# A change to a kernel

A Trainium2 kernel in Tile for eight cores. Each change is traced through the code before it is run; then its result is given, and at the end why.

## The inputs

From the reference program:

~~~python
kernel_name = 'mk_sandwich_d1_jaxref_r8_fd0450'
~~~

The reference program's inputs, by name, type and shape, before any split over the cores:

~~~text
L0_attn_hidden_states: bfloat16 [2, 512, 512]
L0_attn_in_proj_w: bfloat16 [18560, 512]
L0_attn_conv_w: bfloat16 [10240, 1, 4]
L0_attn_conv_b: bfloat16 [10240]
L0_attn_dt_bias: bfloat16 [128]
L0_attn_D: bfloat16 [128]
L0_attn_norm_w: bfloat16 [8192]
L0_attn_out_proj_w: bfloat16 [512, 8192]
L0_ffn_w1: bfloat16 [1376, 512]
L0_ffn_w3: bfloat16 [1376, 512]
L0_ffn_w2: bfloat16 [512, 1376]
L0_ffn_lora_A1: bfloat16 [16, 512]
L0_ffn_lora_B1: bfloat16 [1376, 16]
L0_ffn_lora_A3: bfloat16 [16, 512]
L0_ffn_lora_B3: bfloat16 [1376, 16]
L0_ffn_lora_A2: bfloat16 [16, 1376]
L0_ffn_lora_B2: bfloat16 [512, 16]
~~~

## The kernel

This version passes the check below.

~~~python
import concourse.bass as bass
from concourse import mybir
from concourse.kernels.custom_comms.mesh import tile_mesh_allgather_device, tile_mesh_alltoall_device
BF = mybir.dt.bfloat16
F32 = mybir.dt.float32
I32 = mybir.dt.int32
ALU = mybir.AluOpType
ACT = mybir.ActivationFunctionType
ALL8 = ("core_a", "core_b", "hbm")
GROUPS = [list(range(8))]
EPS = 1e-5
def input_shard_spec():
    return {
        "L0_attn_dt_bias": (ALL8,),
        "L0_attn_D": (ALL8,),
        "L0_attn_norm_w": (ALL8,),
        "L0_attn_out_proj_w": (None, ALL8),
    }
def kernel(tc, ins, outs):
    with tc.manual_schedule():
        body(tc, ins, outs)
def body(tc, ins, outs):
    nc = tc.nc
    V, S, G, PE, SP = nc.vector, nc.scalar, nc.gpsimd, nc.tensor, nc.sync
    hs = ins["L0_attn_hidden_states"].rearrange("b s d -> (b s) d")
    win = ins["L0_attn_in_proj_w"]
    convw = ins["L0_attn_conv_w"].rearrange("c o k -> c (o k)")
    convb = ins["L0_attn_conv_b"]
    wo = ins["L0_attn_out_proj_w"]
    w1, w3, w2 = ins["L0_ffn_w1"], ins["L0_ffn_w3"], ins["L0_ffn_w2"]
    out = outs[0].rearrange("b s d -> (b s) d")
    pid_sp = SP.partition_id()
    pid_g = G.partition_id()
    pid_v = V.partition_id()
    with tc.sbuf_pool(name="con", bufs=1) as con, tc.sbuf_pool(name="wk", bufs=2) as wk, \
            tc.psum_pool(name="ps", bufs=1) as ps:
        def bank(shape, dt=F32):
            return ps.tile(shape, dt, name="bk", tag="bk", bufs=8)
        def h2k(shape, dt=BF, name="h2"):
            return wk.tile(shape, dt, name=name, tag="h2", bufs=8)
        S.preload_act_table_set("natural_log_exp_and_others")
        xr = con.tile([128, 8, 512], BF, name="xr", tag="xr")
        hs_t = hs.rearrange("(t p) d -> p t d", p=128)
        for i in range(4):
            (SP if i < 2 else S).dma_start(out=xr[:, 2 * i:2 * i + 2, :], in_=hs_t[:, 2 * i:2 * i + 2, :])
        ident = con.tile([128, 128], BF, name="ident")
        tri = con.tile([128, 128], BF, name="tri")
        tri32 = con.tile([128, 128], F32, name="tri32")
        trigt = con.tile([128, 128], BF, name="trigt")
        ones32 = con.tile([128, 128], F32, name="ones32")
        iot = con.tile([128, 128], I32, name="iot")
        V.memset(ident[:], 1.0)
        V.memset(tri[:], 1.0)
        V.memset(trigt[:], 1.0)
        V.memset(ones32[:], 1.0)
        eps_t = con.tile([128, 1], F32, name="eps_t")
        V.memset(eps_t[:], EPS)
        nh = con.tile([128, 1], F32, name="nh")
        V.memset(nh[:], -0.5)
        G.affine_select(out=ident[:], in_=ident[:], pattern=[[-1, 128]], compare_op=ALU.is_equal, fill=0.0, base=0, channel_multiplier=1)
        G.affine_select(out=tri[:], in_=tri[:], pattern=[[1, 128]], compare_op=ALU.is_ge, fill=0.0, base=0, channel_multiplier=-1)
        G.affine_select(out=trigt[:], in_=trigt[:], pattern=[[-1, 128]], compare_op=ALU.is_ge, fill=0.0, base=-1, channel_multiplier=1)
        G.iota(iot[:], pattern=[[1, 128]], base=1, channel_multiplier=0)
        V.tensor_copy(tri32[:], tri[:])
        aneg = con.tile([128, 16], F32, name="aneg")
        V.tensor_scalar(aneg[:], iot[:, bass.ds(pid_v * 16, 16)], -1.0, None, op0=ALU.mult)
        wdt = con.tile([128, 4, 16], BF, name="wdt")
        wbc = con.tile([128, 2, 4, 128], BF, name="wbc")
        wx = con.tile([128, 2, 4, 512], BF, name="wx", tag="wx")
        wg = con.tile([128, 2, 4, 512], BF, name="wg", tag="wg")
        woT = con.tile([128, 8, 512], BF, name="woT")
        w1T = con.tile([128, 4, 1376], BF, name="w1T")
        w3T = con.tile([128, 4, 1376], BF, name="w3T")
        w2T = con.tile([128, 11, 512], BF, name="w2T")
        a1s = con.tile([128, 4, 16], BF, name="a1s")
        a3s = con.tile([128, 4, 16], BF, name="a3s")
        a2s = con.tile([128, 11, 16], BF, name="a2s")
        cw = con.tile([128, 10, 4], BF, name="cw")
        cb = con.tile([128, 10], BF, name="cb")
        dtb = con.tile([128, 16], BF, name="dtb")
        dd = con.tile([128, 16], BF, name="dd")
        nw = con.tile([128, 8], BF, name="nw")
        bcat = con.tile([128, 11, 32], BF, name="bcat")
        b2s = con.tile([128, 4, 16], BF, name="b2s")
        x_own = [con.tile([64, 512], BF, name="x_own%d" % b) for b in range(2)]
        TR = SP.dma_start_transpose
        with nc.allow_non_contiguous_dma(reason="small params"):
            G.dma_start(out=cw[:, 0:8, :], in_=convw[bass.ds(pid_g * 1024, 1024), :].rearrange("(c p) k -> p c k", p=128))
            G.dma_start(out=cw[:, 8, :], in_=convw[bass.ds(pid_g * 128 + 8192, 128), :])
            G.dma_start(out=cw[:, 9, :], in_=convw[bass.ds(pid_g * 128 + 9216, 128), :])
            G.dma_start(out=cb[:, 0:8], in_=convb[bass.ds(pid_g * 1024, 1024)].rearrange("(c p) -> p c", p=128))
            G.dma_start(out=cb[:, 8:9], in_=convb[bass.ds(pid_g * 128 + 8192, 128)].unsqueeze(1))
            G.dma_start(out=cb[:, 9:10], in_=convb[bass.ds(pid_g * 128 + 9216, 128)].unsqueeze(1))
            TR(out=wdt[:], in_=win[bass.ds(pid_sp * 16 + 18432, 16), :])
            SP.dma_start(out=dtb[:], in_=ins["L0_attn_dt_bias"][:].unsqueeze(0).to_broadcast([128, 16]))
            TR(out=wbc[:, 0], in_=win[bass.ds(pid_sp * 128 + 16384, 128), :])
            TR(out=wbc[:, 1], in_=win[bass.ds(pid_sp * 128 + 17408, 128), :])
            for i in range(2):
                TR(out=wx[:, i], in_=win[bass.ds(pid_sp * 1024 + 8192 + 512 * i, 512), :])
            for i in range(2):
                TR(out=wg[:, i], in_=win[bass.ds(pid_sp * 1024 + 512 * i, 512), :])
            SP.dma_start(out=dd[:], in_=ins["L0_attn_D"][:].unsqueeze(0).to_broadcast([128, 16]))
            SP.dma_start(out=nw[:], in_=ins["L0_attn_norm_w"].rearrange("(k p) -> p k", p=128))
            TR(out=woT[:], in_=wo[:])
            TR(out=w1T[:], in_=w1[:])
            TR(out=w3T[:], in_=w3[:])
            TR(out=w2T[:, 0:10, :], in_=w2[:, 0:1280])
            TR(out=w2T[:, 10:11, :], in_=w2[:, 1248:1376])
            TR(out=a1s[:], in_=ins["L0_ffn_lora_A1"][:])
            TR(out=a3s[:], in_=ins["L0_ffn_lora_A3"][:])
            TR(out=a2s[:, 0:10, :], in_=ins["L0_ffn_lora_A2"][:, 0:1280])
            TR(out=a2s[:, 10:11, :], in_=ins["L0_ffn_lora_A2"][:, 1248:1376])
            for o, nm in ((0, "L0_ffn_lora_B1"), (16, "L0_ffn_lora_B3")):
                SP.dma_start(out=bcat[:, 0:10, o:o + 16], in_=ins[nm][0:1280, :].rearrange("(j p) r -> p j r", p=128))
                SP.dma_start(out=bcat[:, 10, o:o + 16], in_=ins[nm][1248:1376, :])
            SP.dma_start(out=b2s[:], in_=ins["L0_ffn_lora_B2"].rearrange("(j p) r -> p j r", p=128))
            for b in range(2):
                for c in range(4):
                    SP.dma_start(out=x_own[b][16 * c:16 * c + 16, :], in_=hs[bass.ds(pid_sp * 16 + (b * 512 + c * 128), 16), :])
        hT = con.tile([128, 4, 1024], BF, name="hT")
        def ln_pair(i):
            mv = wk.tile([128, 2, 2], F32, name="mvp")
            for j in range(2):
                st = wk.tile([128, 6], F32, name="st")
                V.bn_stats(st[:], xr[:, 2 * i + j, :])
                V.bn_aggr(mv[:, j, :], st[:])
            rs = wk.tile([128, 2], F32, name="rsp")
            S.activation(rs[:], mv[:, :, 1], ACT.Ln, bias=eps_t[:])
            S.activation(rs[:], rs[:], ACT.Exp, scale=-0.5)
            for j in range(2):
                t = 2 * i + j
                xn = h2k([128, 512], name="xn")
                V.tensor_scalar(xn[:], xr[:, t, :], mv[:, j, 0:1], rs[:, j:j + 1], op0=ALU.subtract, op1=ALU.mult)
                pt = bank([128, 4, 128], BF)
                for k in range(4):
                    PE.transpose(pt[:, k, :], xn[:, k * 128:(k + 1) * 128], ident[:])
                S.copy(hT[:, :, t * 128:(t + 1) * 128], pt[:])
        dt = con.tile([128, 8, 16], F32, name="dt")
        dA = con.tile([128, 8, 16], F32, name="dA")
        ee = con.tile([128, 3, 8, 16], F32, name="ee")
        def dt_a(b):
            bs = slice(b * 4, b * 4 + 4)
            pdt = bank([128, 4, 16])
            for t in range(4):
                for k in range(4):
                    PE.matmul(pdt[:, t, :], lhsT=hT[:, k, (b * 4 + t) * 128:(b * 4 + t + 1) * 128], rhs=wdt[:, k, :], start=(k == 0), stop=(k == 3))
            z = wk.tile([128, 4, 16], F32, name="z")
            V.tensor_tensor(z[:], pdt[:], dtb[:].unsqueeze(1).to_broadcast([128, 4, 16]), op=ALU.add)
            az = wk.tile([128, 4, 16], F32, name="az")
            V.scalar_tensor_tensor(az[:], z[:], -1.0, z[:], op0=ALU.mult, op1=ALU.max)
            S.activation(az[:], az[:], ACT.Exp, scale=-1.0)
            S.activation(az[:], az[:], ACT.Ln, bias=1.0)
            V.scalar_tensor_tensor(dt[:, bs], z[:], 0.0, az[:], op0=ALU.max, op1=ALU.add)
            V.tensor_scalar(dt[:, bs], dt[:, bs], 0.001, 100.0, op0=ALU.max, op1=ALU.min)
            V.tensor_tensor(dA[:, bs], dt[:, bs], aneg[:].unsqueeze(1).to_broadcast([128, 4, 16]), op=ALU.mult)
        def dt_b(b):
            bs = slice(b * 4, b * 4 + 4)
            pcs = bank([128, 2, 64])
            dAf = dA[:, bs].rearrange("p t h -> p (t h)")
            PE.matmul(pcs[:, 0, :], lhsT=tri32[:], rhs=dAf, start=True, stop=True)
            PE.matmul(pcs[:, 1, :], lhsT=ones32[:], rhs=dAf, start=True, stop=True)
            cs = wk.tile([128, 2, 64], F32, name="cs")
            V.tensor_copy(cs[:], pcs[:])
            S.activation(ee[:, 0:2, bs], cs[:].rearrange("p a (t h) -> p a t h", h=16), ACT.Exp)
            dif = wk.tile([128, 4, 16], F32, name="dif")
            V.tensor_tensor(dif[:].rearrange("p t h -> p (t h)"), cs[:, 1, :], cs[:, 0, :], op=ALU.subtract)
            S.activation(ee[:, 2, bs], dif[:], ACT.Exp)
            V.tensor_tensor(ee[:, 2, bs], ee[:, 2, bs], dt[:, bs], op=ALU.mult)
        Rt, Lt = {}, {}
        def rmat(t, eng):
            for q in range(2):
                R = wk.tile([128, 8, 128], BF, name="R", bufs=3)
                Rt[t, q] = R
                if eng is V:
                    for h in range(8):
                        V.tensor_scalar(R[:, h, :], tri[:], dA[:, t, q * 8 + h:q * 8 + h + 1], None, op0=ALU.mult)
                else:
                    G.tensor_tensor(R[:], tri[:].unsqueeze(1).to_broadcast([128, 8, 128]),
                                    dA[:, t, q * 8:q * 8 + 8].unsqueeze(2).to_broadcast([128, 8, 128]), op=ALU.mult)
        def seg(t, q):
            if q == 0:
                Lt[t] = wk.tile([128, 16, 128], BF, name="L", bufs=5)
            pg = bank([128, 4, 128])
            PE.matmul(pg[:].rearrange("p h l -> p (h l)"), lhsT=trigt[:], rhs=Rt[t, q // 2][:, (q % 2) * 4:(q % 2) * 4 + 4, :], start=True, stop=True)
            S.activation(Lt[t][:, q * 4:q * 4 + 4, :], pg[:], ACT.Exp)
        acc = {}
        P4 = [con.tile([128, 516], BF, name="P%d" % i) for i in range(4)]
        pctr = [0]
        Pof = {}
        def proj(b, ct):
            pp = bank([128, 512])
            for k in range(4):
                w = wbc[:, ct - 8, k, :] if ct >= 8 else wx[:, ct // 4, k, (ct % 4) * 128:(ct % 4 + 1) * 128]
                PE.matmul(pp[:], lhsT=w, rhs=hT[:, k, b * 512:(b + 1) * 512], start=(k == 0), stop=(k == 3))
            P = P4[pctr[0] % 4]
            pctr[0] += 1
            S.copy(P[:, 4:516], pp[:])
            Pof[b, ct] = P
        def conv(b, ct):
            P = Pof[b, ct]
            if ct >= 8:
                if ct == 8:
                    acc[b, 'bc'] = wk.tile([128, 2, 512], BF, name="accbc", bufs=1)
                a = acc[b, 'bc'][:, ct - 8, :]
            else:
                acc[b, ct] = wk.tile([128, 512], BF, name="acc", bufs=9)
                a = acc[b, ct][:]
            V.tensor_scalar(a, P[:, 4:516], cwf[:, ct, 3:4], cbf[:, ct:ct + 1], op0=ALU.mult, op1=ALU.add)
            for k in range(3):
                tm = wk.tile([128, 512], BF, name="tm", bufs=2)
                V.tensor_scalar(tm[:], P[:, 1 + k:513 + k], cwf[:, ct, k:k + 1], None, op0=ALU.mult)
                V.tensor_tensor(a, a, tm[:], op=ALU.add)
        bcT, btok, xtok, sg = {}, {}, {}, {}
        def bc_silu(b):
            bcT[b] = wk.tile([128, 2, 512], BF, name="bcT")
            btok[b] = wk.tile([128, 4, 128], BF, name="btok")
            S.activation(bcT[b][:], acc[b, 'bc'][:], ACT.Silu)
            pt = bank([128, 4, 128], BF)
            for t in range(4):
                PE.transpose(pt[:, t, :], bcT[b][:, 0, t * 128:(t + 1) * 128], ident[:])
            V.tensor_copy(btok[b][:], pt[:])
        def xT(b, i):
            if i == 0:
                xtok[b] = con.tile([128, 4, 1024], BF, name="xtok%d" % b, tag=("xtok", "wx")[b])
            pt = bank([128, 4, 2, 128], BF)
            for j in range(2):
                for t in range(4):
                    PE.transpose(pt[:, t, j, :], acc[b, 2 * i + j][:, t * 128:(t + 1) * 128], ident[:])
            S.activation(xtok[b][:, :, i * 256:(i + 1) * 256], pt[:].rearrange("p t j c -> p t (j c)"), ACT.Silu)
        def gate(t, j):
            if j == 0:
                sg[t] = wk.tile([128, 1024], BF, name="sg", bufs=5)
            pp = bank([128, 512])
            for k in range(4):
                PE.matmul(pp[:], lhsT=hT[:, k, t * 128:(t + 1) * 128], rhs=wg[:, j, k, :], start=(k == 0), stop=(k == 3))
            S.activation(sg[t][:, j * 512:(j + 1) * 512], pp[:], ACT.Silu)
        DI = con.tile([128, 16, 128], BF, name="DI")
        def make_di():
            G.tensor_tensor(DI[:], ident[:].unsqueeze(1).to_broadcast([128, 16, 128]),
                            dd[:].unsqueeze(2).to_broadcast([128, 16, 128]), op=ALU.mult)
        xd, xw, tm2, prev, ygs, ygTs, sss = {}, {}, {}, {}, {}, {}, {}
        def s1(b, c):
            t = b * 4 + c
            tk = slice(c * 128, (c + 1) * 128)
            pcb = bank([128, 128])
            PE.matmul(pcb[:], lhsT=bcT[b][:, 0, tk], rhs=bcT[b][:, 1, tk], start=True, stop=True)
            cbm = wk.tile([128, 128], BF, name="cbm")
            V.tensor_tensor(cbm[:], pcb[:], tri[:], op=ALU.mult)
            V.tensor_tensor(Lt[t][:], Lt[t][:], cbm[:].unsqueeze(1).to_broadcast([128, 16, 128]), op=ALU.mult)
            xt = xtok[b][:, c, :].rearrange("p (h d) -> p h d", d=64)
            if c < 3:
                xw[t] = h2k([128, 16, 64], name="xw")
                G.tensor_tensor(xw[t][:], xt, ee[:, 2, t, :].unsqueeze(2).to_broadcast([128, 16, 64]), op=ALU.mult)
            xd[t] = h2k([128, 16, 64], name="xd")
            G.tensor_tensor(xd[t][:], xt, dt[:, t, :].unsqueeze(2).to_broadcast([128, 16, 64]), op=ALU.mult)
        def stt(b, c):
            t = b * 4 + c
            np_ = wk.tile([128, 1024], BF, name="prev", bufs=3)
            if c > 0:
                tm2 = h2k([128, 16, 64], name="tm2")
                G.tensor_tensor(tm2[:], prev[t - 1][:].rearrange("p (h d) -> p h d", d=64),
                                ee[:, 1, t, :].unsqueeze(2).to_broadcast([128, 16, 64]), op=ALU.mult)
                tm2f = tm2[:].rearrange("p h d -> p (h d)")
            xwf = xw[t][:].rearrange("p h d -> p (h d)")
            for j in range(2):
                sl = slice(j * 512, (j + 1) * 512)
                pst = bank([128, 512])
                PE.matmul(pst[:], lhsT=btok[b][:, c, :], rhs=xwf[:, sl], start=True, stop=True)
                if c == 0:
                    S.copy(np_[:, sl], pst[:])
                else:
                    V.tensor_tensor(np_[:, sl], pst[:], tm2f[:, sl], op=ALU.add)
            prev[t] = np_
        pys, pos = {}, {}
        def s2(b, c):
            t = b * 4 + c
            tk = slice(c * 128, (c + 1) * 128)
            for j in range(2):
                if c > 0:
                    po = bank([128, 512])
                    PE.matmul(po[:], lhsT=bcT[b][:, 1, tk], rhs=prev[t - 1][:, j * 512:(j + 1) * 512], start=True, stop=True)
                    pos[t, j] = po
            for j in range(2):
                py = bank([128, 512])
                for i in range(8):
                    h = j * 8 + i
                    o = py[:, i * 64:(i + 1) * 64]
                    PE.matmul(o, lhsT=DI[:, h, :], rhs=xtok[b][:, c, h * 64:(h + 1) * 64], start=True, stop=False)
                    PE.matmul(o, lhsT=Lt[t][:, h, :], rhs=xd[t][:, h, :], start=False, stop=True)
                pys[t, j] = py
        def s3(b, c):
            t = b * 4 + c
            yg = h2k([128, 1024], name="yg")
            ygs[t] = yg
            t1 = h2k([128, 16, 64], name="t1") if c > 0 else None
            for j in range(2):
                if c > 0:
                    V.tensor_tensor(t1[:, j * 8:j * 8 + 8, :], pos[t, j][:].rearrange("p (h d) -> p h d", d=64),
                                    ee[:, 0, t, j * 8:j * 8 + 8].unsqueeze(2).to_broadcast([128, 8, 64]), op=ALU.mult)
            for j in range(2):
                sl = slice(j * 512, (j + 1) * 512)
                if c > 0:
                    V.tensor_tensor(yg[:, sl], pys[t, j][:], t1[:, j * 8:j * 8 + 8, :].rearrange("p h d -> p (h d)"), op=ALU.add)
                else:
                    V.tensor_tensor(yg[:, sl], pys[t, j][:], sg[t][:, sl], op=ALU.mult)
            if c > 0:
                V.tensor_tensor(yg[:], yg[:], sg[t][:], op=ALU.mult)
        def s4(b, c):
            t = b * 4 + c
            yg = ygs[t]
            pt = bank([128, 8, 128], BF)
            for k in range(8):
                PE.transpose(pt[:, k, :], yg[:, k * 128:(k + 1) * 128], ident[:])
            sq = h2k([128, 1024], name="sq")
            ss = wk.tile([128, 1], F32, name="ss")
            S.activation(sq[:], yg[:], ACT.Square, accum_out=ss[:])
            ygT = h2k([128, 8, 128], name="ygT")
            ygTs[t] = ygT
            S.copy(ygT[:], pt[:])
            r1 = wk.tile([128, 1], F32, name="r1", bufs=3)
            sss[t] = r1
            V.tensor_scalar(r1[:], ss[:], 1.0 / 1024.0, EPS, op0=ALU.mult, op1=ALU.add)
            G.tensor_tensor(r1[:], r1[:], nh[:], op=ALU.pow)
        def s5(b, c):
            t = b * 4 + c
            pout = bank([128, 512])
            for k in range(8):
                PE.matmul(pout[:], lhsT=ygTs[t][:, k, :], rhs=woT[:, k, :], start=(k == 0), stop=(k == 7))
            part = wk.tile([128, 512], BF, name="part", bufs=2)
            S.activation(part[:], pout[:], ACT.Copy, scale=sss[t][:, 0:1])
            o = recv[64 * b + 16 * c:64 * b + 16 * c + 16]
            cc.remote_dma_broadcast_einops(o, part[:], remote_sem=cc.sems[b], rearrange="R (S p) f -> S p R f")
        aT = con.tile([128, 2, 4, 128], BF, name="aT")
        a2T = con.tile([128, 11, 128], BF, name="a2T")
        bT = con.tile([128, 1408], BF, name="bT")
        b2T = con.tile([128, 512], BF, name="b2T")
        def prep0():
            G.memset(aT[:], 0.0)
            G.memset(a2T[:], 0.0)
            G.memset(bT[:], 0.0)
            G.memset(b2T[:], 0.0)
        def prep1():
            for k in range(8):
                V.tensor_scalar(woT[:, k, :], woT[:, k, :], nwf[:, k:k + 1], None, op0=ALU.mult)
        def prep2():
            V.tensor_copy(aT[:, 0, :, 0:16], a1s[:])
            V.tensor_copy(aT[:, 1, :, 16:32], a3s[:])
            V.tensor_copy(a2T[:, :, 0:16], a2s[:])
            for j0 in range(0, 11, 6):
                n = min(6, 11 - j0)
                pt = bank([32, 6, 128], BF)
                for j in range(n):
                    PE.transpose(pt[:, j, :], bcat[:, j0 + j, :], ident[:])
                V.tensor_scalar(bT[0:32, j0 * 128:(j0 + n) * 128], pt[:, 0:n, :].rearrange("p j c -> p (j c)"), 2.0, None, op0=ALU.mult)
            pt = bank([16, 4, 128], BF)
            for j in range(4):
                PE.transpose(pt[:, j, :], b2s[:, j, :], ident[:])
            V.tensor_scalar(b2T[0:16, :], pt[:].rearrange("p j c -> p (j c)"), 2.0, None, op0=ALU.mult)
        F = {}
        def rstd_small(src):
            st = wk.tile([64, 6], F32, name="st6")
            V.bn_stats(st[:], src)
            mv = wk.tile([64, 2], F32, name="mv6")
            V.bn_aggr(mv[:], st[:])
            rs = wk.tile([64, 1], F32, name="rs6")
            V.tensor_scalar(rs[:], mv[:, 1:2], EPS, None, op0=ALU.add)
            G.tensor_tensor(rs[:], rs[:], nh[0:64], op=ALU.pow)
            return mv, rs
        def f0(b):
            cc.wait_inc(cc.sems[b], 64, acquire=[recv[64 * b:64 * b + 64]])
            po = bank([64, 512])
            for r in range(8):
                PE.matmul(po[:], lhsT=ident[64 * b:64 * b + 64, 64 * b:64 * b + 64], rhs=recv[64 * b:64 * b + 64, r, :], start=(r == 0), stop=(r == 7))
            mv, rs = rstd_small(po[:])
            x1 = wk.tile([64, 512], F32, name="x1")
            V.tensor_scalar(x1[:], po[:], mv[:, 0:1], rs[:, 0:1], op0=ALU.subtract, op1=ALU.mult)
            V.tensor_tensor(x1[:], x1[:], x_own[b][:], op=ALU.add)
            mv, rs = rstd_small(x1[:])
            hn = h2k([64, 512], name="hn")
            V.tensor_scalar(hn[:], x1[:], mv[:, 0:1], rs[:, 0:1], op0=ALU.subtract, op1=ALU.mult)
            F[b, 'x1'], F[b, 'hn'] = x1, hn
        def f1(b):
            pt = bank([128, 4, 64], BF)
            for k in range(4):
                PE.transpose(pt[:, k, :], F[b, 'hn'][:, k * 128:(k + 1) * 128], ident[0:64, 0:64])
            h2T = wk.tile([128, 4, 64], BF, name="h2T")
            V.tensor_copy(h2T[:], pt[:])
            pu = bank([128, 2, 64])
            for m in range(2):
                for k in range(4):
                    PE.matmul(pu[:, m, :], lhsT=aT[:, m, k, :], rhs=h2T[:, k, :], start=(k == 0), stop=(k == 3))
            u = wk.tile([128, 2, 64], BF, name="u")
            V.tensor_copy(u[:], pu[:])
            F[b, 'h2T'], F[b, 'u'] = h2T, u
        def f2(b, i):
            j0 = i * 4
            n = min(4, 11 - j0)
            h2T, u = F[b, 'h2T'], F[b, 'u']
            if i == 0:
                F[b, 'g'] = h2k([128, 11, 64], name="g")
            g = F[b, 'g']
            pf = bank([128, 2, 4, 64])
            for m, wT in ((0, w1T), (1, w3T)):
                for j in range(j0, j0 + n):
                    c0 = min(j * 128, 1248)
                    o = pf[:, m, j - j0, :]
                    for k in range(4):
                        PE.matmul(o, lhsT=wT[:, k, c0:c0 + 128], rhs=h2T[:, k, :], start=(k == 0), stop=False)
                    PE.matmul(o, lhsT=bT[:, j * 128:(j + 1) * 128], rhs=u[:, m, :], start=False, stop=True)
            sl = wk.tile([128, 4, 64], BF, name="sl")
            S.activation(sl[:, 0:n, :], pf[:, 0, 0:n, :], ACT.Silu)
            V.tensor_tensor(g[:, j0:j0 + n, :], pf[:, 1, 0:n, :], sl[:, 0:n, :], op=ALU.mult)
            if i == 2:
                V.memset(g[0:32, 10, :], 0.0)
        def f3(b):
            g = F[b, 'g']
            pf2 = bank([64, 512])
            for j in range(11):
                PE.matmul(pf2[:], lhsT=g[:, j, :], rhs=w2T[:, j, :], start=(j == 0), stop=False)
            pv = bank([128, 64])
            for j in range(11):
                PE.matmul(pv[:], lhsT=a2T[:, j, :], rhs=g[:, j, :], start=(j == 0), stop=(j == 10))
            vv = wk.tile([128, 64], BF, name="vv")
            V.tensor_copy(vv[:], pv[:])
            PE.matmul(pf2[:], lhsT=vv[:], rhs=b2T[:], start=False, stop=True)
            F[b, 'pf2'] = pf2
        def f4(b):
            pf2 = F[b, 'pf2']
            mv, rs = rstd_small(pf2[:])
            ln2 = h2k([64, 512], F32, name="ln2")
            V.tensor_scalar(ln2[:], pf2[:], mv[:, 0:1], rs[:, 0:1], op0=ALU.subtract, op1=ALU.mult)
            fin = h2k([64, 512], name="fin")
            V.tensor_tensor(fin[:], ln2[:], F[b, 'x1'][:], op=ALU.add)
            cc.remote_dma_broadcast_einops(every[64 * b:64 * b + 64], fin[:], remote_sem=cc.sems[2 + b], repeat="R p f -> S p R f")
        def f5(b):
            cc.wait_inc(cc.sems[2 + b], 16, acquire=[every[64 * b:64 * b + 64]])
            ov = out.rearrange("(b c r p) d -> b c p r d", b=2, c=4, r=8)
            for c in range(4):
                SP.dma_start(out=ov[b, c], in_=every[64 * b + 16 * c:64 * b + 16 * c + 16])
        cwf = con.tile([128, 10, 4], F32, name="cwf")
        cbf = con.tile([128, 10], F32, name="cbf")
        nwf = con.tile([128, 8], F32, name="nwf")
        for p_ in P4:
            V.memset(p_[:, 0:4], 0.0)
        ln_pair(0)
        ln_pair(1)
        V.tensor_copy(cwf[:], cw[:])
        V.tensor_copy(cbf[:], cb[:])
        dt_a(0)
        proj(0, 8)
        proj(0, 9)
        rmat(0, V)
        rmat(1, G)
        conv(0, 8)
        dt_b(0)
        proj(0, 0)
        conv(0, 9)
        seg(0, 0)
        seg(0, 1)
        ln_pair(2)
        seg(0, 2)
        seg(0, 3)
        proj(0, 1)
        rmat(2, G)
        conv(0, 0)
        ln_pair(3)
        proj(0, 2)
        conv(0, 1)
        for q in range(4):
            seg(1, q)
        dt_a(1)
        proj(0, 3)
        conv(0, 2)
        rmat(3, G)
        dt_b(1)
        proj(0, 4)
        conv(0, 3)
        for q in range(4):
            seg(2, q)
        proj(0, 5)
        conv(0, 4)
        proj(0, 6)
        conv(0, 5)
        for q in range(4):
            seg(3, q)
        proj(0, 7)
        prep0()
        make_di()
        bc_silu(0)
        gate(0, 0)
        xT(0, 0)
        gate(0, 1)
        conv(0, 6)
        xT(0, 1)
        gate(1, 0)
        conv(0, 7)
        xT(0, 2)
        gate(1, 1)
        gate(2, 0)
        xT(0, 3)
        gate(2, 1)
        gate(3, 0)
        gate(3, 1)
        recv = con.tile([128, 8, 512], BF, name="recv", tag="xr")
        every = con.tile([128, 8, 512], BF, name="every")
        with tc.collective(replica_groups=GROUPS, shared_outs=[recv[:], every[:]], sems=4) as cc:
            V.tensor_copy(nwf[:], nw[:])
            def A1(i):
                todo = [lambda: (rmat(4, G), proj(1, 8)), lambda: (conv(1, 8), proj(1, 9)), lambda: (conv(1, 9), [seg(4, q) for q in range(4)]),
                        lambda: (proj(1, 0), rmat(5, G)), lambda: (conv(1, 0), proj(1, 1)), lambda: (conv(1, 1), [seg(5, q) for q in range(4)]),
                        lambda: (proj(1, 2), rmat(6, G)), lambda: (conv(1, 2), proj(1, 3)), lambda: (conv(1, 3), [seg(6, q) for q in range(4)]),
                        lambda: (proj(1, 4), rmat(7, G)), lambda: (conv(1, 4), proj(1, 5)), lambda: (conv(1, 5), proj(1, 6)),
                        lambda: conv(1, 6), lambda: (proj(1, 7), conv(1, 7)), lambda: [seg(7, q) for q in range(4)],
                        lambda: (bc_silu(1), xT(1, 0)), lambda: gate(4, 0),
                        lambda: (xT(1, 1), gate(4, 1)), lambda: gate(5, 0), lambda: (xT(1, 2), gate(5, 1)),
                        lambda: gate(6, 0), lambda: (gate(6, 1), xT(1, 3)), lambda: (gate(7, 0), gate(7, 1))]
                if i < len(todo):
                    todo[i]()
            def B(b):
                yield s1(b, 0)
                yield s1(b, 1)
                yield stt(b, 0)
                yield s2(b, 0)
                yield s3(b, 0)
                yield s1(b, 2)
                yield stt(b, 1)
                yield s2(b, 1)
                yield s4(b, 0)
                yield s3(b, 1)
                yield s5(b, 0)
                yield s1(b, 3)
                yield stt(b, 2)
                yield s2(b, 2)
                yield s4(b, 1)
                yield s3(b, 2)
                yield s5(b, 1)
                yield s2(b, 3)
                yield s4(b, 2)
                yield s3(b, 3)
                yield s5(b, 2)
                yield s4(b, 3)
                yield s5(b, 3)
            for i, _ in enumerate(B(0)):
                A1(i)
                if i == 7:
                    prep1()
                if i == 12:
                    prep2()
            for i, _ in enumerate(B(1)):
                if i == 3:
                    f0(0)
                if i == 6:
                    f1(0)
                if i in (8, 10, 12):
                    f2(0, (i - 8) // 2)
                if i == 15:
                    f3(0)
                if i == 17:
                    f4(0)
                if i == 22:
                    f5(0)
            f0(1)
            f1(1)
            for i in range(3):
                f2(1, i)
            f3(1)
            f4(1)
            f5(1)
~~~

## The check

Each version is built for the chip and then run in the instruction-level simulator with its race detector on. The run must end, and the outputs must be finite and agree with the reference within bounds. A version can fail by a data race, a semaphore race, a deadlock, NaN or inf, wrong values, a read of memory that it has not written, or a refusal by the build. The simulator fills memory that was never written with NaN and refuses most reads of bytes that still belong to an earlier tile. Tile gives a tile its slot at its first write; tiles of one tag take their slots in the order in which the code first writes them, while other ready work may be reordered; a deadlock over slots is found when the kernel is built.

## Change 1, to the kernel above

~~~diff
--- before.py
+++ after.py
@@ -29,20 +29,19 @@
     wo = ins["L0_attn_out_proj_w"]
     w1, w3, w2 = ins["L0_ffn_w1"], ins["L0_ffn_w3"], ins["L0_ffn_w2"]
     out = outs[0].rearrange("b s d -> (b s) d")
-    pid_sp = SP.partition_id()
-    pid_g = G.partition_id()
-    pid_v = V.partition_id()
     with tc.sbuf_pool(name="con", bufs=1) as con, tc.sbuf_pool(name="wk", bufs=2) as wk, \
             tc.psum_pool(name="ps", bufs=1) as ps:
         def bank(shape, dt=F32):
             return ps.tile(shape, dt, name="bk", tag="bk", bufs=8)
         def h2k(shape, dt=BF, name="h2"):
             return wk.tile(shape, dt, name=name, tag="h2", bufs=8)
-        S.preload_act_table_set("natural_log_exp_and_others")
         xr = con.tile([128, 8, 512], BF, name="xr", tag="xr")
         hs_t = hs.rearrange("(t p) d -> p t d", p=128)
         for i in range(4):
-            (SP if i < 2 else S).dma_start(out=xr[:, 2 * i:2 * i + 2, :], in_=hs_t[:, 2 * i:2 * i + 2, :])
+            (SP if i % 2 == 0 else S).dma_start(out=xr[:, i, :], in_=hs_t[:, i, :])
+        pid_sp = SP.partition_id()
+        S.preload_act_table_set("natural_log_exp_and_others")
+        S.dma_start(out=xr[:, 4:8, :], in_=hs_t[:, 4:8, :])
         ident = con.tile([128, 128], BF, name="ident")
         tri = con.tile([128, 128], BF, name="tri")
         tri32 = con.tile([128, 128], F32, name="tri32")
@@ -62,6 +61,8 @@
         G.affine_select(out=trigt[:], in_=trigt[:], pattern=[[-1, 128]], compare_op=ALU.is_ge, fill=0.0, base=-1, channel_multiplier=1)
         G.iota(iot[:], pattern=[[1, 128]], base=1, channel_multiplier=0)
         V.tensor_copy(tri32[:], tri[:])
+        pid_g = G.partition_id()
+        pid_v = V.partition_id()
         aneg = con.tile([128, 16], F32, name="aneg")
         V.tensor_scalar(aneg[:], iot[:, bass.ds(pid_v * 16, 16)], -1.0, None, op0=ALU.mult)
         wdt = con.tile([128, 4, 16], BF, name="wdt")
@@ -183,53 +184,60 @@
             pg = bank([128, 4, 128])
             PE.matmul(pg[:].rearrange("p h l -> p (h l)"), lhsT=trigt[:], rhs=Rt[t, q // 2][:, (q % 2) * 4:(q % 2) * 4 + 4, :], start=True, stop=True)
             S.activation(Lt[t][:, q * 4:q * 4 + 4, :], pg[:], ACT.Exp)
-        acc = {}
-        P4 = [con.tile([128, 516], BF, name="P%d" % i) for i in range(4)]
+        NP = 6
+        Pb = [con.tile([128, 516], BF, name="P%d" % i) for i in range(NP)]
         pctr = [0]
-        Pof = {}
+        Pof, accbc, axs = {}, {}, {}
+        dg = con.tile([128, 8, 3, 128], BF, name="dg")
+        def make_dg():
+            for ct in range(8):
+                G.tensor_tensor(dg[:, ct], ident[:].unsqueeze(1).to_broadcast([128, 3, 128]),
+                                cw[:, ct, 0:3].unsqueeze(2).to_broadcast([128, 3, 128]), op=ALU.mult)
         def proj(b, ct):
             pp = bank([128, 512])
             for k in range(4):
                 w = wbc[:, ct - 8, k, :] if ct >= 8 else wx[:, ct // 4, k, (ct % 4) * 128:(ct % 4 + 1) * 128]
                 PE.matmul(pp[:], lhsT=w, rhs=hT[:, k, b * 512:(b + 1) * 512], start=(k == 0), stop=(k == 3))
-            P = P4[pctr[0] % 4]
+            P = Pb[pctr[0] % NP]
             pctr[0] += 1
             S.copy(P[:, 4:516], pp[:])
             Pof[b, ct] = P
-        def conv(b, ct):
+            if ct < 8:
+                a = wk.tile([128, 512], BF, name="ax", bufs=NP)
+                V.tensor_scalar(a[:], P[:, 4:516], cwf[:, ct, 3:4], cbf[:, ct:ct + 1], op0=ALU.mult, op1=ALU.add)
+                axs[b, ct] = a
+        def convbc(b, ct):
             P = Pof[b, ct]
-            if ct >= 8:
-                if ct == 8:
-                    acc[b, 'bc'] = wk.tile([128, 2, 512], BF, name="accbc", bufs=1)
-                a = acc[b, 'bc'][:, ct - 8, :]
-            else:
-                acc[b, ct] = wk.tile([128, 512], BF, name="acc", bufs=9)
-                a = acc[b, ct][:]
+            if ct == 8:
+                accbc[b] = wk.tile([128, 2, 512], BF, name="accbc", bufs=1)
+            a = accbc[b][:, ct - 8, :]
             V.tensor_scalar(a, P[:, 4:516], cwf[:, ct, 3:4], cbf[:, ct:ct + 1], op0=ALU.mult, op1=ALU.add)
             for k in range(3):
-                tm = wk.tile([128, 512], BF, name="tm", bufs=2)
+                tm = wk.tile([128, 512], BF, name="tm", bufs=1)
                 V.tensor_scalar(tm[:], P[:, 1 + k:513 + k], cwf[:, ct, k:k + 1], None, op0=ALU.mult)
                 V.tensor_tensor(a, a, tm[:], op=ALU.add)
         bcT, btok, xtok, sg = {}, {}, {}, {}
         def bc_silu(b):
             bcT[b] = wk.tile([128, 2, 512], BF, name="bcT")
             btok[b] = wk.tile([128, 4, 128], BF, name="btok")
-            S.activation(bcT[b][:], acc[b, 'bc'][:], ACT.Silu)
+            S.activation(bcT[b][:], accbc[b][:], ACT.Silu)
             pt = bank([128, 4, 128], BF)
             for t in range(4):
                 PE.transpose(pt[:, t, :], bcT[b][:, 0, t * 128:(t + 1) * 128], ident[:])
             V.tensor_copy(btok[b][:], pt[:])
-        def xT(b, i):
-            if i == 0:
+        def xT(b, ct):
+            if ct == 0:
                 xtok[b] = con.tile([128, 4, 1024], BF, name="xtok%d" % b, tag=("xtok", "wx")[b])
-            pt = bank([128, 4, 2, 128], BF)
-            for j in range(2):
-                for t in range(4):
-                    PE.transpose(pt[:, t, j, :], acc[b, 2 * i + j][:, t * 128:(t + 1) * 128], ident[:])
-            S.activation(xtok[b][:, :, i * 256:(i + 1) * 256], pt[:].rearrange("p t j c -> p t (j c)"), ACT.Silu)
+            pt = bank([128, 4, 128])
+            P = Pof[b, ct]
+            for t in range(4):
+                for k in range(3):
+                    PE.matmul(pt[:, t, :], lhsT=P[:, 1 + k + t * 128:129 + k + t * 128], rhs=dg[:, ct, k, :], start=(k == 0), stop=False)
+                PE.matmul(pt[:, t, :], lhsT=axs[b, ct][:, t * 128:(t + 1) * 128], rhs=ident[:], start=False, stop=True)
+            S.activation(xtok[b][:, :, ct * 128:(ct + 1) * 128], pt[:], ACT.Silu)
         def gate(t, j):
             if j == 0:
-                sg[t] = wk.tile([128, 1024], BF, name="sg", bufs=5)
+                sg[t] = wk.tile([128, 1024], BF, name="sg", bufs=4)
             pp = bank([128, 512])
             for k in range(4):
                 PE.matmul(pp[:], lhsT=hT[:, k, t * 128:(t + 1) * 128], rhs=wg[:, j, k, :], start=(k == 0), stop=(k == 3))
@@ -440,80 +448,70 @@
         cwf = con.tile([128, 10, 4], F32, name="cwf")
         cbf = con.tile([128, 10], F32, name="cbf")
         nwf = con.tile([128, 8], F32, name="nwf")
-        for p_ in P4:
+        for p_ in Pb:
             V.memset(p_[:, 0:4], 0.0)
+        prep0()
         ln_pair(0)
         ln_pair(1)
         V.tensor_copy(cwf[:], cw[:])
         V.tensor_copy(cbf[:], cb[:])
         dt_a(0)
+        make_dg()
         proj(0, 8)
         proj(0, 9)
         rmat(0, V)
-        rmat(1, G)
-        conv(0, 8)
-        dt_b(0)
+        rmat(2, G)
+        convbc(0, 8)
         proj(0, 0)
-        conv(0, 9)
         seg(0, 0)
         seg(0, 1)
-        ln_pair(2)
+        proj(0, 1)
+        convbc(0, 9)
         seg(0, 2)
         seg(0, 3)
-        proj(0, 1)
-        rmat(2, G)
-        conv(0, 0)
+        dt_b(0)
+        ln_pair(2)
+        proj(0, 2)
+        rmat(1, V)
         ln_pair(3)
-        proj(0, 2)
-        conv(0, 1)
+        proj(0, 3)
+        for q in range(4):
+            seg(2, q)
+        rmat(3, G)
+        dt_a(1)
+        proj(0, 4)
         for q in range(4):
             seg(1, q)
-        dt_a(1)
-        proj(0, 3)
-        conv(0, 2)
-        rmat(3, G)
         dt_b(1)
-        proj(0, 4)
-        conv(0, 3)
-        for q in range(4):
-            seg(2, q)
         proj(0, 5)
-        conv(0, 4)
-        proj(0, 6)
-        conv(0, 5)
         for q in range(4):
             seg(3, q)
+        bc_silu(0)
+        xT(0, 0)
+        xT(0, 1)
+        proj(0, 6)
+        xT(0, 2)
         proj(0, 7)
-        prep0()
+        for i in range(3, 8):
+            xT(0, i)
         make_di()
-        bc_silu(0)
         gate(0, 0)
-        xT(0, 0)
         gate(0, 1)
-        conv(0, 6)
-        xT(0, 1)
         gate(1, 0)
-        conv(0, 7)
-        xT(0, 2)
         gate(1, 1)
-        gate(2, 0)
-        xT(0, 3)
-        gate(2, 1)
-        gate(3, 0)
-        gate(3, 1)
         recv = con.tile([128, 8, 512], BF, name="recv", tag="xr")
         every = con.tile([128, 8, 512], BF, name="every")
         with tc.collective(replica_groups=GROUPS, shared_outs=[recv[:], every[:]], sems=4) as cc:
             V.tensor_copy(nwf[:], nw[:])
             def A1(i):
-                todo = [lambda: (rmat(4, G), proj(1, 8)), lambda: (conv(1, 8), proj(1, 9)), lambda: (conv(1, 9), [seg(4, q) for q in range(4)]),
-                        lambda: (proj(1, 0), rmat(5, G)), lambda: (conv(1, 0), proj(1, 1)), lambda: (conv(1, 1), [seg(5, q) for q in range(4)]),
-                        lambda: (proj(1, 2), rmat(6, G)), lambda: (conv(1, 2), proj(1, 3)), lambda: (conv(1, 3), [seg(6, q) for q in range(4)]),
-                        lambda: (proj(1, 4), rmat(7, G)), lambda: (conv(1, 4), proj(1, 5)), lambda: (conv(1, 5), proj(1, 6)),
-                        lambda: conv(1, 6), lambda: (proj(1, 7), conv(1, 7)), lambda: [seg(7, q) for q in range(4)],
-                        lambda: (bc_silu(1), xT(1, 0)), lambda: gate(4, 0),
-                        lambda: (xT(1, 1), gate(4, 1)), lambda: gate(5, 0), lambda: (xT(1, 2), gate(5, 1)),
-                        lambda: gate(6, 0), lambda: (gate(6, 1), xT(1, 3)), lambda: (gate(7, 0), gate(7, 1))]
+                todo = [lambda: gate(2, 0), lambda: gate(2, 1), lambda: (gate(3, 0), rmat(4, G)), lambda: (gate(3, 1), proj(1, 8)),
+                        lambda: (convbc(1, 8), proj(1, 9)), lambda: (convbc(1, 9), [seg(4, q) for q in range(4)]),
+                        lambda: (rmat(5, G), proj(1, 0)), lambda: (proj(1, 1),), lambda: [seg(5, q) for q in range(4)],
+                        lambda: (proj(1, 2), rmat(6, G)), lambda: proj(1, 3), lambda: proj(1, 4),
+                        lambda: ([seg(6, q) for q in range(4)], rmat(7, G)), lambda: proj(1, 5), lambda: [seg(7, q) for q in range(4)],
+                        lambda: (bc_silu(1), xT(1, 0), xT(1, 1)), lambda: (proj(1, 6), xT(1, 2)),
+                        lambda: (proj(1, 7), xT(1, 3)), lambda: (xT(1, 4), xT(1, 5)), lambda: (xT(1, 6), xT(1, 7)),
+                        lambda: (gate(4, 0), gate(4, 1)), lambda: (gate(5, 0), gate(5, 1)), lambda: gate(6, 0), ]
                 if i < len(todo):
                     todo[i]()
             def B(b):
@@ -547,6 +545,8 @@
                 if i == 12:
                     prep2()
             for i, _ in enumerate(B(1)):
+                if i < 3:
+                    gate((6, 7, 7)[i], (1, 0, 1)[i])
                 if i == 3:
                     f0(0)
                 if i == 6:
~~~

### Trace

1. The hunks, in order.
 - Head: the `partition_id()` calls and table preload move; `xr` loads become four single-row DMAs plus `xr[:, 4:8, :]`.
 - Convolution: six `Pb` buffers instead of four `P4`; new `dg`; new tag `ax` (6) replaces `acc` (9); `tm` has 1 buffer.
 - `xT`: works per channel tile, with 16 matmuls into one fp32 bank; `sg` goes from 5 to 4.
 - Prologue: new order, with `rmat(0, V)`, `rmat(2, G)`, `rmat(1, V)`, `rmat(3, G)`; `prep0` comes first and `make_dg` is added.
 - `A1`: new list, with `xT(1, 0)` and `xT(1, 1)` ahead of `proj(1, 6)` and `proj(1, 7)`.
 - `B(1)`: three gates in the first three trips.

2. Loads. Rows 0 to 3 are loaded singly and 4:8 in one DMA, so all eight rows of `xr` are written. `pid_sp` is set before its first use in `TR(out=wdt...)`, `pid_g` before the `cw` loads and `pid_v` before `aneg`. Closed.

3. `dg`: is its operand available and legal? `make_dg` runs on GpSimd with SBUF operands `ident` and `cw`. `cw[:, 0:8, :]` comes from the earlier DMA, and the output is `[128, 3, 128]` bf16. No PSUM is touched. Closed.

4. The algebra of `xT`. `lhsT=P[:, 1 + k + t * 128:129 + k + t * 128]` is 128 channels by 128 tokens, and the diagonal rhs scales and transposes it. At t=3, k=2 the slice is 387:515, inside 516. Tap 3 and the bias arrive through `axs` times `ident`. `pt` is 4*128*4 = 2048 bytes, one bank. The four groups run one after another. The Trainium skill's PSUM page says that `first_mm` clears bits, not data, so finished groups keep their sums. Values are right.

5. `Pb` reuse. Batch 0: ct 8, 9, 0..5 take P0, P1, P2, P3, P4, P5, P0, P1. `proj(0, 6)` takes P2 after `xT(0, 0)` read it; `proj(0, 7)` takes P3 after `xT(0, 1)`. Batch 1 starts at counter 10: ct 8 gets P4, 9 gets P5, 0..5 get P0..P5, 6 gets P0 after `xT(1, 0)`, and 7 gets P1 after `xT(1, 1)`. Tag `ax` follows the same pattern with six slots. Columns 0:4 stay zero. Closed.

6. Space, 32-byte padding. Pool `con`: `xr` 8192, constants 2368, `aneg` and `wdt` 192, `wbc` 2048, `wx`, `wg`, `woT` 24576, FFN weights 33280, LoRA and small parameters 1664, `x_own` 2048, `hT` 8192, `dt`, `dA`, `ee` 2560, `Pb` 6336, `dg` 6144, `xtok0` 8192, `DI` 4096, `aT` to `b2T` 8704, fp32 copies 256, `every` 8192: 127040. Pool `wk`: `h2` 16384, `R` 6144, `L` 20480, `ax` 6144, `accbc` 2048, `tm` 1024, `bcT` and `btok` 6144, `sg` 8192, `cbm` 512, `prev` 6144, `part` 2048, `x1` 4096, the others 5920: 85280. The total is 212320 against about 208 KiB. It fits by about 500 bytes.

7. Tag `R`, three slots, two tiles per `rmat`. Write order: (0,0), (0,1), (2,0), (2,1), (1,0), (1,1). (2,1) needs (0,0) freed by `seg(0, 1)`; GpSimd waits there, and nothing before `seg(0, 1)` needs it. (1,0) takes the slot freed by `seg(0, 3)`. Which release serves (1,1)? Live tiles are (2,0), (2,1) and (1,0). The first to go is (2,0), after `seg(2, 0)` and `seg(2, 1)`, both written later than `rmat(1, V)`.

8. Is that later release reachable? The tile is written on VectorE: `V.tensor_scalar(R[:, h, :], tri[:], ...)`. Next on VectorE comes `ln_pair(3)`. On TensorE, the transposes of `ln_pair(3)` stand ahead of `seg(2, 0)` and read `xn`, which VectorE writes after the blocked tile. Taken in written order: VectorE waits for `seg(2, 1)`, `seg(2, 1)` waits behind the transposes, and the transposes wait for VectorE. That is a cycle. The body runs under `tc.manual_schedule()`, whose name points to written order. If ready work may pass the blocked write, `ln_pair(3)` goes first and the cycle opens. In the earlier version the corresponding wait sat on GpSimd, with nothing behind it that TensorE needed.

9. Tag `wx`, one slot. `xtok[b] = con.tile(... tag=("xtok", "wx")[b])` gives `xtok[1]` the slot of the weights `wx`. Its first write is the Silu of `xT(1, 0)` at i=15. `proj(1, 6)` at i=16 and `proj(1, 7)` at i=17 still read `wx[:, ct // 4, k, ...]`. In the earlier list `proj(1, 7)` preceded `xT(1, 0)`. The Silu must therefore wait for two projections written later.

10. Can those projections run while ScalarE waits? Take ScalarE in written order and count the banks first written from `xT(1, 0)` on: `xT(1, 0)` 1, `xT(1, 1)` 2, `s5(0, 1)` 3, `proj(1, 6)` 4, `xT(1, 2)` 5, then `s2(0, 3)` with two `po` and two `py` makes 9, before `proj(1, 7)`. The first five are drained only by ScalarE, all behind the Silu: `S.activation(part...)`, `S.copy(P...)` and the Silus. Of the four from `s2`, only three banks remain and the last `py` finds none, while `s3(0, 3)`, which drains them, is written after `proj(1, 7)`. So `proj(1, 7)` never issues, `wx` is never released and the Silu never runs. This is a second cycle.

11. With reordering allowed on ScalarE, `part` and the P copy drain, three banks stay held, `s2` takes four and `proj(1, 7)` the eighth, so the second cycle also opens. Both therefore depend on whether the order is held. The release depends on all accessors, so waiting is the reading supported.

12. Other slots. `sg` with four: `gate(4, 0)` at i=20 follows `s3(0, 0)` at i=4; `gate(6, 0)` at i=22 follows `s3(0, 2)` at i=15; `gate(7, 0)` in `B(1)` follows `s3(0, 3)` at i=19. `L` with five: `seg(5, 0)` at i=8 follows `s2(0, 0)` at i=3; `seg(6, 0)` at i=12 can use the slot of chunk 1, freed at i=7; `seg(7, 0)` at i=14 follows `s2(0, 2)` at i=13. Closed.

13. Weighing. Arithmetic, space and buffer reuse hold. Two tiles need slots whose last readers are written later: the second half of `rmat(1, V)`, met first, and `xtok[1]` over `wx`. Each closes a cycle when engines keep the written order, and a slot cycle is found at build. The residual doubt is reordering, which would open both. The forecast is a deadlock, first at tag `R`.

Verdict before the run: it deadlocks (chance of passing: 24 in 100).

### Result

The version deadlocked.

~~~text
concourse.bass_interp.DeadlockException: Deadlock detected!
Tile R_451 (needed by I-452, InstTensorScalarPtr from kernel.py::177) is waiting for a slot of tag 'R' (without tag= or offset=, a tile's tag is its name) of pool 'wk' (bufs=3); all of that tag's slots are held by R_344, R_346, R_442.
If the tiles on a line above must be live at the same time, raise bufs= for their tag or give some of them another tag.
Core 0, ins I-453, InstTensorScalarPtr from kernel.py::177 deadlocked waiting for instruction I-452, InstTensorScalarPtr from kernel.py::177 to start in instruction I-453
Core 0, ins I-454, InstTensorScalarPtr from kernel.py::177 deadlocked waiting for instruction I-453, InstTensorScalarPtr from kernel.py::177 to start in instruction I-454
Core 0, ins I-462, InstBNStats from kernel.py::126 deadlocked waiting for instruction I-459, InstTensorScalarPtr from kernel.py::177 to start in instruction I-462
Core 0, ins I-463, InstBNStatsAggregate from kernel.py::127 deadlocked waiting for instruction I-462, InstBNStats from kernel.py::126 to complete in instruction I-463
Core 0, ins I-465, InstBNStats from kernels/ti
~~~

## Trying a fix

Steps 7 and 8 found this: R_451 is `rmat(1, V)`'s second tile, R_344 and R_346 chunk 2's, R_442 its first half; I-462 is `ln_pair(3)` stuck behind it. The message is cut. Steps 9 and 10 name the same slip over `wx`, mended here by channel halves.

~~~diff
--- before.py
+++ after.py
@@ -68,5 +68,5 @@
         wdt = con.tile([128, 4, 16], BF, name="wdt")
         wbc = con.tile([128, 2, 4, 128], BF, name="wbc")
-        wx = con.tile([128, 2, 4, 512], BF, name="wx", tag="wx")
+        wx = [con.tile([128, 4, 512], BF, name="wx%d" % i, tag="wx%d" % i) for i in range(2)]
         wg = con.tile([128, 2, 4, 512], BF, name="wg", tag="wg")
         woT = con.tile([128, 8, 512], BF, name="woT")
@@ -98,5 +98,5 @@
             TR(out=wbc[:, 1], in_=win[bass.ds(pid_sp * 128 + 17408, 128), :])
             for i in range(2):
-                TR(out=wx[:, i], in_=win[bass.ds(pid_sp * 1024 + 8192 + 512 * i, 512), :])
+                TR(out=wx[i][:], in_=win[bass.ds(pid_sp * 1024 + 8192 + 512 * i, 512), :])
             for i in range(2):
                 TR(out=wg[:, i], in_=win[bass.ds(pid_sp * 1024 + 512 * i, 512), :])
@@ -197,5 +197,5 @@
             pp = bank([128, 512])
             for k in range(4):
-                w = wbc[:, ct - 8, k, :] if ct >= 8 else wx[:, ct // 4, k, (ct % 4) * 128:(ct % 4 + 1) * 128]
+                w = wbc[:, ct - 8, k, :] if ct >= 8 else wx[ct // 4][:, k, (ct % 4) * 128:(ct % 4 + 1) * 128]
                 PE.matmul(pp[:], lhsT=w, rhs=hT[:, k, b * 512:(b + 1) * 512], start=(k == 0), stop=(k == 3))
             P = Pb[pctr[0] % NP]
@@ -227,6 +227,7 @@
             V.tensor_copy(btok[b][:], pt[:])
         def xT(b, ct):
-            if ct == 0:
-                xtok[b] = con.tile([128, 4, 1024], BF, name="xtok%d" % b, tag=("xtok", "wx")[b])
+            hf = ct // 4
+            if ct % 4 == 0:
+                xtok[b, hf] = con.tile([128, 4, 512], BF, name="xtok%d_%d" % (b, hf), tag=("xtok%d", "wx%d")[b] % hf)
             pt = bank([128, 4, 128])
             P = Pof[b, ct]
@@ -235,5 +236,5 @@
                     PE.matmul(pt[:, t, :], lhsT=P[:, 1 + k + t * 128:129 + k + t * 128], rhs=dg[:, ct, k, :], start=(k == 0), stop=False)
                 PE.matmul(pt[:, t, :], lhsT=axs[b, ct][:, t * 128:(t + 1) * 128], rhs=ident[:], start=False, stop=True)
-            S.activation(xtok[b][:, :, ct * 128:(ct + 1) * 128], pt[:], ACT.Silu)
+            S.activation(xtok[b, hf][:, :, (ct % 4) * 128:(ct % 4 + 1) * 128], pt[:], ACT.Silu)
         def gate(t, j):
             if j == 0:
@@ -256,10 +257,12 @@
             V.tensor_tensor(cbm[:], pcb[:], tri[:], op=ALU.mult)
             V.tensor_tensor(Lt[t][:], Lt[t][:], cbm[:].unsqueeze(1).to_broadcast([128, 16, 128]), op=ALU.mult)
-            xt = xtok[b][:, c, :].rearrange("p (h d) -> p h d", d=64)
+            xt = [xtok[b, j][:, c, :].rearrange("p (h d) -> p h d", d=64) for j in range(2)]
             if c < 3:
                 xw[t] = h2k([128, 16, 64], name="xw")
-                G.tensor_tensor(xw[t][:], xt, ee[:, 2, t, :].unsqueeze(2).to_broadcast([128, 16, 64]), op=ALU.mult)
+                for j in range(2):
+                    G.tensor_tensor(xw[t][:, j * 8:j * 8 + 8, :], xt[j], ee[:, 2, t, j * 8:j * 8 + 8].unsqueeze(2).to_broadcast([128, 8, 64]), op=ALU.mult)
             xd[t] = h2k([128, 16, 64], name="xd")
-            G.tensor_tensor(xd[t][:], xt, dt[:, t, :].unsqueeze(2).to_broadcast([128, 16, 64]), op=ALU.mult)
+            for j in range(2):
+                G.tensor_tensor(xd[t][:, j * 8:j * 8 + 8, :], xt[j], dt[:, t, j * 8:j * 8 + 8].unsqueeze(2).to_broadcast([128, 8, 64]), op=ALU.mult)
         def stt(b, c):
             t = b * 4 + c
@@ -294,5 +297,5 @@
                     h = j * 8 + i
                     o = py[:, i * 64:(i + 1) * 64]
-                    PE.matmul(o, lhsT=DI[:, h, :], rhs=xtok[b][:, c, h * 64:(h + 1) * 64], start=True, stop=False)
+                    PE.matmul(o, lhsT=DI[:, h, :], rhs=xtok[b, j][:, c, i * 64:(i + 1) * 64], start=True, stop=False)
                     PE.matmul(o, lhsT=Lt[t][:, h, :], rhs=xd[t][:, h, :], start=False, stop=True)
                 pys[t, j] = py
@@ -473,9 +476,9 @@
         ln_pair(2)
         proj(0, 2)
-        rmat(1, V)
         ln_pair(3)
         proj(0, 3)
         for q in range(4):
             seg(2, q)
+        rmat(1, V)
         rmat(3, G)
         dt_a(1)
~~~

`rmat(1, V)` now follows `seg(2, 1)`. `rmat(3, G)`'s second tile still waits on GpSimd for `seg(1, 1)`, which needs nothing behind it. The first `xtok` half waits for `proj(1, 3)`, the second, begun by `xT(1, 4)`, for `proj(1, 7)`, all earlier. Bytes stay equal. The risks are the thin margin of about 500 bytes and slips in the halved indexing; the slot counts otherwise close, so passing is likely. Chance of passing: 85 in 100.

The patched version passed the check.

The run confirms that the two mends together pass, not on a chip; neither was run alone, so the `wx` halves are not proven needed. The patch cures the slot cycle by ordering `rmat(1, V)` after the `seg(2, q)` loop. It gives up starting that `rmat` before `ln_pair(3)`, and `xw` and `xd` now take two GpSimd instructions each instead of one. The rest of the change stays.

## Why change 1 failed

The rule, from the message and the order in which each engine keeps its code, is that a slot must not wait for a reader queued behind work that the blocked engine has still to do.

Here VectorE waited for `seg(2, 1)`, which TensorE holds behind the transposes of `ln_pair(3)`, and those need VectorE's work behind the blocked write. The printed part of the message shows the VectorE half; the TensorE half is read from the code.

The first kernel let second tiles wait for later `seg` calls too, in `rmat(1, G)`, `rmat(2, G)` and `rmat(3, G)`. Those waits stood on GpSimd, and no releasing `seg` needed anything behind them.

On a chip. The build stops while the instructions are being ordered, so no program exists and nothing reaches a chip.

The trace in hindsight. The forecast of a deadlock, first at tag `R`, was right. Steps 7 and 8 decided it. The byte sums in step 6 recount correctly.

Step 8's "nothing behind it that TensorE needed" is too wide: `rmat(3, G)` stood behind it and `seg(3, q)` reads it. The true fact is that nothing behind such a wait was needed before the releasing `seg` had run.

Step 8 also took written order from a name. The result settles the doubt for VectorE, since `ln_pair(3)` did not pass.

Step 13's count of two tiles is short: the second tiles of `rmat(2, G)` and `rmat(3, G)` also need slots whose last readers, `seg(0, 1)` and `seg(1, 1)`, are written later, but those waits sit on GpSimd and close no cycle of their own.

The `wx` cycle of steps 9 and 10 was never reached by a run. Their count of nine banks holds. The patched version lacks that cycle, because the first half of `xtok` waits for `proj(1, 3)` at the latest, and the second is begun by `xT(1, 4)`, after `proj(1, 7)`.

To carry over. When a change reorders the writers or readers of a tag, moves them to another engine or cuts the tag's slots, list the live tiles at each first write. Then check that the releasing reader does not depend, through its own engine's queue or another's, on work that the blocked engine does only after that write.
